# A change to a kernel

A Trainium2 kernel in raw Bass. Each change is traced through the code before it is run; then its result is given, and at the end why.

## The inputs

From the reference program:

~~~python
kernel_name = 'mk_flamingo_gated_d2_seqx_r8_c0b0f7'
~~~

The reference program's inputs, by name, type and shape:

~~~text
x: float32 [64, 64, 256]
ctx_512: float32 [64, 64, 64]
g_xattn: float32 [2]
g_ffn: float32 [2]
L0_ffn_gate_w: float32 [64, 256]
L0_ffn_gu_w: float32 [64, 128, 256]
L0_ffn_dp_w: float32 [64, 256, 64]
L0_ffn_sh_gate_w: float32 [64, 256]
L0_ffn_sh_up_w: float32 [64, 256]
L0_ffn_sh_down_w: float32 [256, 64]
L0_ffn_sh_gate1_w: float32 [1, 256]
L1_xattn_Wc: float32 [256, 256]
L1_xattn_bc: float32 [256]
L1_ffn_w_fc: float32 [1024, 256]
L1_ffn_w_proj: float32 [256, 1024]
~~~

## The kernel

This version passes the check below. Parts that the changes do not touch are left out, as marked.

~~~python
import numpy as np
import concourse.bass as bass
from concourse import mybir
ALU = mybir.AluOpType
ACT = mybir.ActivationFunctionType
AX = mybir.AxisListType
F32 = mybir.dt.float32
F16 = mybir.dt.float16
BF16 = mybir.dt.bfloat16
RMAX = bass.bass_isa.ReduceOp.max
P = 128
B, S, H = 64, 64, 256
C = 64
NT = B * S // P
G = 4
E, I = 64, 64
NPAIR = E // 2
CH = 512
NCH = B * S // CH
TPC = CH // P
KT = H // P
FF = 1024
NF = FF // P
PW = KT * 2 * P + H
SMW = 4 * 64
EPS = 1e-5
# ... lines 27 to 32 stand in the diff
    for name, width in (("ident", P), ("mask0", 8), ("mask1", 4), ("neg0", 8), ("neg1", 4),
                        ("vmask0", 4 * C), ("vmask1", 2 * C), ("ones0", 4 * 8), ("ones1", 2 * 4)):
        out[name] = (at, width)
        at += width
    return out, at
def const_table():
    cols, width = const_columns()
# ... lines 40 to 45 left out
    for layer, (nk, d) in enumerate(LAYERS):
# ... lines 47 to 57 left out
def known(t):
    return isinstance(t, int)
def stand_alone(eng, side):
    eng.sem_inc(side, 1)
def inside(t):
# ... lines 63 to 87 stand in the diff
    cols, CW = const_columns()
    x = sb("x", [P, NT, H])
    cst = sb("cst", [P, CW])
    region = sb("region", [P, NPAIR * PW * 2], F16)
    WH = region[:, 0:NPAIR * PW].rearrange("p (n w) -> p n w", w=PW)
    WL = region[:, NPAIR * PW:2 * NPAIR * PW].rearrange("p (n w) -> p n w", w=PW)
# ... lines 94 to 97 left out
    tg = sb("tg", [P, 4])
    neghalf = sb("neghalf", [P, 1])
    epsilon = sb("epsilon", [P, 1])
    small_h = sb("small_h", [P, KT, SMW], F16)
# ... lines 102 to 112 stand in the diff
        n = int(np.prod(shape))
        size = 4 if dt == F32 else 2
        a = used[0]
        used[0] += -(-n * size // 64) * 16
        assert used[0] <= arena_bytes // 4, used[0] * 4
        v = arena[:, a:a + -(-n * size // 4)]
        if dt != F32:
            v = v.bitcast(dt)
        if len(shape) == 2:
            v = v.rearrange("p (a b) -> p a b", b=shape[1])
        if len(shape) == 3:
            v = v.rearrange("p (a b c) -> p a b c", b=shape[1], c=shape[2])
        if len(shape) == 4:
            v = v.rearrange("p (a b c d) -> p a b c d", b=shape[1], c=shape[2], d=shape[3])
        return v
    W0 = C + 8
    XG = [carve([G, C + W0]) for _ in range(2)]
# ... lines 130 to 133 left out
    VD = [carve([2, 4 * W0]) for _ in range(2)]
    EX = [carve([512]) for _ in range(4)]
    PVS = carve([G, P])
    RC = carve([G, 8])
    ON = [carve([H]) for _ in range(2)]
    ont_at = used[0]
# ... lines 140 to 145 stand in the diff
    XCH, XCL = carve([KT, CH], F16), carve([KT, CH], F16)
    WNT, WCT = carve([CH], F16), carve([CH], F16)
    LG, MR, EXL, MK, WU = carve([E]), carve([E]), carve([E]), carve([E]), carve([E])
    WD = carve([2, E])
    V8, NV, SU, RI = carve([8]), carve([1]), carve([1]), carve([1])
    SL = [carve([CH]) for _ in range(2)]
    IN = [carve([CH]) for _ in range(2)]
    IH = [carve([CH], F16) for _ in range(3)]
    IL = [carve([CH], F16) for _ in range(3)]
    SG = carve([CH])
# ... lines 156 to 168 stand in the diff
    WP = fr[:, 10240:10240 + NF * H]
# ... lines 170 to 175 stand in the diff
    H8 = [hb[:, 12288 + 4096 * n:12288 + 4096 * (n + 1)].rearrange("p (f t) -> p f t", f=NF) for n in range(2)]
    bank = [nc.alloc_psum_tensor(f"bank{n}", [P, 512], F32) for n in range(8)]
# ... lines 178 to 180 left out
    ident = cv("ident")
    d_small, d_late, d_sel, d_w = (sem(n) for n in ("d_small", "d_late", "d_sel", "d_w"))
# ... lines 183 to 201 stand in the diff
        return x[:, bass.ds(t, 1), :].rearrange("p a h -> p (a h)") if not known(t) else x[:, t, :]
    def attention_shape(layer):
        nk, d = LAYERS[layer]
        return nk, d, nk // 2, C + nk, G * nk * S // 512, nk // 4
    mnames = ("tp_ready", "xt_hi", "xt_ready", "lg_ready", "lg_done", "v8_done", "mr_done", "nv_done", "ex_done", "mk_done",
              "wu_done", "ri_done", "wd_done", "wt_ready", "wt_hi", "wts_ready", "turned",
              "g_ready", "u_ready", "wb_ready", "sl_ready", "ut_done", "in_ready", "ih_ready", "il_ready", "dn_done",
# ... lines 209 to 216 stand in the diff
        def _(sp):
            sp.dma_start(cst[:, :], consts).then_inc(d_small, 16)
            sp.dma_start(x[:, 0:4, :], xv[:, 0:4, :]).then_inc(d_x[0], 16)
            for n, g in enumerate(gates):
                sp.dma_start(gate[:, 2 * n:2 * n + 2], g.rearrange("(a d) -> a d", a=1).to_broadcast([P, 2])).then_inc(d_small, 16)
# ... lines 222 to 239 left out
            sp.wait_ge(A[0]["x_done"], NT)
            sp.wait_ge(wlo_done, NPAIR)
            sp.dma_start(sel.rearrange("p n m -> p (n m)"), sel_in).then_inc(d_sel, 16)
            sp.wait_ge(M["dn_done"], NCH * ST)
            sp.dma_start(wc, wc_in).then_inc(d_late, 16)
# ... lines 245 to 257 stand in the diff
            pool.memset(epsilon[:, :], EPS).then_inc(half_set, 1)
            pool.wait_ge(half_set, 2)
# ... lines 260 to 270 stand in the diff
                vmask, ones = cv(f"vmask{layer}"), cv(f"ones{layer}")
                if layer == 0:
                    pool.wait_ge(d_small, 16 * 3)
                else:
                    pool.wait_ge(M["ft_done"], NT)
                for j in range(2):
                    for b in range(2):
# ... lines 278 to 283 stand in the diff
                        if past(t, 0):
                            pool.wait_ge(a["sc_ready"], (t + 1) * 2 * (nk // 4))
                        if layer == 0 and known(t) and t in (-2, 2):
                            pool.wait_ge(kv_ready, 1 if t < 0 else 2)
                            pool.wait_ge(d_ctx[t > 0], 32)
                        for b in range(2):
                            for dst, keys, m in ((KD1[j], KH, mask), (KD2[j], KL, neg)):
                                pool.tensor_tensor(dst[:, b, 0:nk * S].rearrange("p (k t) -> p k t", k=nk),
                                                   keys[:, bass.ds((t + 2) * 2 + b, 1), :].to_broadcast([P, nk, S]),
                                                   m.unsqueeze(2).to_broadcast([P, nk, S]), ALU.mult).then_inc(a["kd_ready"], 1)
                        if past(t, 0):
                            pool.wait_ge(a["pv_ready"], t + 1)
                        for b in range(2):
# ... lines 297 to 303 stand in the diff
                pool.tensor_tensor(IL[s % 3], IN[s % 2], IH[s % 3], ALU.subtract).then_inc(M["il_ready"], 1)
            for t in range(TPC):
                rstd(t, t % 2, 1)
            def chunk(c, back, ahead):
                for s in range(ST):
                    low(c * ST + s + 1, s)
                    if ahead and s % 8 == 0 and s < NPAIR:
                        i = s // 8
# ... lines 312 to 320 stand in the diff
                if past(c, 2):
# ... lines 322 to 328 stand in the diff
            act.wait_ge(d_small, 16 * 3)
            act.activation(tg[:, :], gate[:, :], ACT.Tanh).then_inc(tanh_done, 1)
            for part, (b0, b1) in enumerate(FIRST):
                act.wait_ge(d_kt[part], 32)
                act.copy(KH[:, b0:b1, :].rearrange("p b t -> p (b t)"), KF[:, b0 * S:b1 * S]).then_inc(kt_hi, 1)
            def attention(layer, a):
                nk, d, npair, w, nmx, nsc = attention_shape(layer)
                def exps(t, j, u):
# ... lines 337 to 341 left out
                    act.activation(EX[(u + (0 if nsc == 2 else 2 * j)) % 4], bank[4 + u % 2][:, :], ACT.Exp,
                                   scale=d ** -0.5).then_inc(a["ex_ready"], 1)
                def step(t, j):
# ... lines 345 to 350 stand in the diff
                    if layer == 0 and inside(t):
                        act.wait_ge(d_w, 16 * (t + 1))
                        act.copy(WH[:, bass.ds(t, 1), :].rearrange("p a w -> p (a w)"), stage[j]).then_inc(whi_done, 1)
                    if inside(t):
# ... lines 355 to 361 left out
                    if inside(t + 1):
                        act.wait_ge(a["t2_ready"], t + 2)
                        act.copy(Q2[1 - j][0:w], bank[1][0:w, :].rearrange("p (g s) -> p g s", g=G)).then_inc(a["q2_ready"], 1)
                    if inside(t):
                        act.wait_ge(a["pv_ready"], t + 1)
                        if past(t, 1):
# ... lines 368 to 374 stand in the diff
                def turn():
                    act.wait_ge(M["tp_ready"], t + 1)
                    act.copy(XNH[:, :, cols_i], bank[7][:, 0:H].rearrange("p (k t) -> p k t", k=KT)).then_inc(M["xt_hi"], 1)
# ... lines 378 to 388 left out
            def chunk(c, back, ahead):
# ... lines 390 to 402 left out
                for s in range(ST):
# ... lines 404 to 409 left out
                    i, at = s // 8, s % 8
# ... lines 411 to 419 left out
                if back:
                    act.wait_ge(M["ft_ready"], c * TPC)
                for k in range(KT):
# ... lines 423 to 458 stand in the diff
            tiles(act, NCH, squares)
        @block.vector
        def _(dve):
# ... lines 462 to 466 left out
            def small_halves():
                dve.wait_ge(d_wsm, 32)
                dve.tensor_copy(small_h[:, :, :].rearrange("p k w -> p (k w)"), smf[:, 0:KT * SMW]).then_inc(sm_hi, 1)
                dve.tensor_copy(shd_h[:, :], smf[0:I, KT * SMW:KT * SMW + H]).then_inc(sm_hi, 1)
                dve.wait_ge(sm_hi, 2)
                dve.tensor_tensor(small_l[:, :, :].rearrange("p k w -> p (k w)"), smf[:, 0:KT * SMW],
# ... lines 473 to 488 stand in the diff
                ln = 0 if layer == 0 else 2
                if layer == 0:
                    low_keys(0)
                    dve.wait_ge(tanh_done, 1)
                else:
                    dve.wait_ge(M["ft_done"], NT)
# ... lines 495 to 499 left out
                def maxima(t, j, u):
                    n = t * nmx + u + 1
                    dve.wait_ge(a["mx_ready"], n)
                    dve.tensor_reduce(XG[j][:, u * gpu:(u + 1) * gpu, 2 * C:C + w],
# ... lines 504 to 509 stand in the diff
                        norm(t + 2, j, ln, [XG[j][:, :, r * C:(r + 1) * C].rearrange("p g (k d) -> p g k d", d=d) for r in range(2)],
                             heads(tile_x(t + 2)))
                    if inside(t - 1):
                        o = bank[7][:, 0:G * w].rearrange("p (g w) -> p g w", g=G)
                        dve.wait_ge(a["ot_ready"], t)
                        dve.reciprocal(RC[:, :, 0:nk], o[:, :, C:w]).then_inc(a["rc_done"], 1)
# ... lines 516 to 532 left out
                        dve.scalar_tensor_tensor(tile_x(t - 1), ON[1 - j], tg[:, 0:1], tile_x(t - 1), ALU.mult, ALU.add).then_inc(a["x_done"], 1)
# ... lines 534 to 540 left out
                    if inside(t + 2):
                        dve.wait_ge(a["q_hi"], t + 3)
                        dve.tensor_tensor(Q1[j][C:P], bank[0][C:P, :].rearrange("p (g s) -> p g s", g=G),
                                          Q1[j][C:P], ALU.subtract).then_inc(a["q_ready"], 1)
                    if inside(t - 1) and layer == 1:
                        dve.wait_ge(a["y_ready"], t)
# ... lines 547 to 556 stand in the diff
            def prep(t, i):
                cols_i = slice(i * P, (i + 1) * P)
                def measure():
                    stats(t, i % 2, 1)
                def normalise():
                    if past(t, 1):
                        dve.wait_ge(M["tp_ready"], t)
                    norm(t, i % 2, 1, [XN], tile_x(t))
# ... lines 565 to 582 left out
                    dve.tensor_tensor(WU, EXL, MK, ALU.mult).then_inc(M["wu_done"], 1)
                    dve.wait_ge(M["wu_done"], 3 * t + 1)
                    dve.tensor_reduce(SU, WU, AX.X, ALU.add).then_inc(M["wu_done"], 1)
# ... lines 586 to 608 left out
            def chunk(c, back, ahead):
                base = c * ST
                for s in range(ST):
# ... lines 612 to 626 left out
                    i, at = s // 8, s % 8
                    if back and at == 2:
                        hand_back((c - 1) * TPC + i)
                    if ahead:
                        if s and at == 0:
                            prep((c + 1) * TPC + i - 1, i - 1)[5]()
                        for part, place in enumerate((0, 1, 4, 5, 6)):
                            if at == place and s < NPAIR:
                                prep((c + 1) * TPC + i, i)[part]()
                if ahead:
                    hand_over(c + 1)
            chunks(dve, chunk)
# ... lines 639 to 707 stand in the diff
            dve.tensor_tensor(FS[:, 21:22], FS[:, 20:21], FS[:, 20:21], ALU.mult).then_inc(F["ams"], 1)
            dve.wait_ge(F["ams"], 6)
            dve.tensor_scalar(FS[:, 20:21], FS[:, 21:22], 1.0 / FP8_MAX, 1e-6, ALU.mult, ALU.max).then_inc(F["ams"], 1)
            dve.wait_ge(F["ams"], 7)
            dve.reciprocal(FS[:, 21:22], FS[:, 20:21]).then_inc(F["ams"], 1)
            dve.tensor_scalar(FS[:, 23:24], FS[:, 20:21], FS[:, 10:11], tg[:, 3:4], ALU.mult, ALU.mult).then_inc(F["ams"], 1)
            dve.wait_ge(F["ams"], 9)
            dve.tensor_scalar(FS[:, 22:23], FS[:, 21:22], GRID, None, ALU.mult).then_inc(F["fs"], 1)
            dve.wait_ge(F["fs"], 1)
            def rounding(c, j):
# ... lines 718 to 728 stand in the diff
            def finish(c):
# ... lines 730 to 738 stand in the diff
        def _(pe):
            def attention(layer, a):
# ... lines 741 to 746 left out
                ln = STAT_BASE[0 if layer == 0 else 2]
                def maxima(t, j, u):
# ... lines 749 to 751 left out
                    for g in range(gpu):
                        for b in range(2):
                            mm = pe.matmul(bank[2 + u % 2][b * S:(b + 1) * S, g * nk * S:(g + 1) * nk * S],
# ... lines 755 to 757 left out
                def scores(t, j, u):
# ... lines 759 to 762 left out
                    for p in range(2):
# ... lines 764 to 766 left out
                        mm = pe.matmul(o, KD2[j][0:w, b, kc], Q2[j][0:w, :, b * S:(b + 1) * S], start=False, stop=True)
                    mm.then_inc(a["sc_ready"], 1)
                def values(t, j, b):
# ... lines 770 to 774 left out
                    for p in range(npair):
                        e = EX[(b * nsc + p // 2 + (0 if nsc == 2 else 2 * j)) % 4]
                        mm = pe.matmul(bank[6][0:w, b * 256:(b + 1) * 256], VD[j][:, b, p * w:(p + 1) * w],
                                       e[:, (p % 2) * 256:(p % 2 + 1) * 256], start=(p == 0), stop=(p == npair - 1))
# ... lines 779 to 784 stand in the diff
                            pe.wait_ge(a["on_ready"], G * (t - 1))
                            if layer == 1:
                                pe.wait_ge(a["y_read"], t - 1)
                        for g in range(G):
                            mm = pe.transpose(bank[7][:, g * w:(g + 1) * w],
# ... lines 790 to 800 left out
                    if inside(t - 1) and layer == 1:
                        pe.wait_ge(a["on_ready"], G * t)
                        for k in range(KT):
                            mm = pe.transpose(bank[7][:, k * P:(k + 1) * P], ON[1 - j][:, k * P:(k + 1) * P], ident)
                        mm.then_inc(a["ont_ready"], 1)
                    if inside(t):
                        for u in range(nsc, 2 * nsc):
                            scores(t, j, u)
                    if inside(t + 1):
# ... lines 810 to 818 stand in the diff
                        mm.then_inc(a["t1_ready"], 1)
                    if inside(t):
                        values(t, j, 0)
                    if inside(t - 1) and layer == 1:
                        pe.wait_ge(a["onts_ready"], t)
                        for k in range(KT):
                            mm = pe.matmul(bank[7][:, 0:H], ONT[1 - j][:, k, :], wc[:, k, :], start=(k == 0), stop=(k == KT - 1))
                        mm.then_inc(a["y_ready"], 1)
                    if inside(t + 1):
# ... lines 828 to 830 left out
                        for g in range(G):
                            mm = pe.transpose(bank[1][0:w, g * P:(g + 1) * P], XG[1 - j][:, g, C:C + w], ident)
                        mm.then_inc(a["t2_ready"], 1)
                    if inside(t):
                        values(t, j, 1)
# ... lines 836 to 846 stand in the diff
                    mm.then_inc(M["tp_ready"], 1)
                def logits():
                    pe.wait_ge(M["xt_ready"], t + 1)
                    n = 0
                    for k in range(KT):
                        for xx, ww in ((XNH, small_h), (XNH, small_l), (XNL, small_h)):
                            mm = pe.matmul(bank[7][:, 0:E], xx[:, k, i * P:(i + 1) * P], ww[:, k, 0:E], start=(n == 0), stop=(n == 3 * KT - 1))
# ... lines 854 to 947 left out
            for i in range(TPC):
                t = (NCH - 1) * TPC + i
                pe.wait_ge(M["ft_done"], t)
                pe.wait_ge(M["dt_ready"], KT * NCH)
                for k in range(KT):
# ... lines 953 to 968 stand in the diff
                for k in range(KT):
                    mm = pe.matmul(bank[f % 4][:, :], WF8[:, k, f * P:(f + 1) * P], X8[:, k, bass.ds(c * CH, CH)],
# ... lines 971 to 985 stand in the diff
                    hidden(c, f, F["r_ready"])
                if past(c, 1):
                    project(c - 1, 1 - j)
            tiles(pe, NCH, first_pass)
            pe.wait_ge(F["hm_done"], NCH * NF)
# ... lines 991 to 1030 left out
~~~

## The check

Each version is built for the chip and then run in the instruction-level simulator with its race detector on. The run must end, and the outputs must be finite and agree with the reference within bounds. A version can fail by a data race, a semaphore race, a deadlock, NaN or inf, wrong values, a read of memory that it has not written, or a refusal by the build. The simulator fills memory that was never written with NaN and refuses most reads of bytes that still belong to an earlier tile. The race detector takes semaphore waits and drains, with what follows from them, as order. Queue order serves between TensorE's matmuls and transposes, except in the row-tile case below; on another engine it does not order a compute instruction's write after an earlier compute instruction's read, whatever the distance. It also counts as data races, when nothing orders them, two engines on one PSUM bank and 32-partition quadrant, reads included; two matmuls from different row tiles of one tiling mode into one bank and quadrant; and two Pool instructions in which different Q7 cores both read or both write the same 16 partitions, the cores being counted from each operand's start partition. A wait on an engine's compute instruction covers its earlier compute instructions. Most reads of SBUF or PSUM bytes last written under another tensor's name are refused, padding included.

## Change 1, to the kernel above

~~~diff
--- before.py
+++ after.py
@@ -27,6 +27,7 @@
 FP8_MAX = 448.0
 GRID = float(2 ** 20)
 FLOOR = 1.5 * 2.0 ** 14
+LAST = (NT, NT + 2)
 LAYERS = ((8, 8), (4, 16))
 def const_columns():
     at, out = 0, {}
@@ -63,25 +64,27 @@
     return not known(t) or 0 <= t < NT
 def past(t, n):
     return not known(t) or t >= n
-def sweep(eng, step):
+def sweep(eng, step, last):
     for t in range(-3, 4):
         step(t, t % 2)
     with eng.Fori(4, NT - 5, 2) as t:
         step(t, 0)
         step(t + 1, 1)
-    for t in range(NT - 4, NT + 1):
+    for t in range(NT - 4, last + 1):
         step(t, t % 2)
 def chunks(eng, body):
     body(0, False, True)
     with eng.Fori(1, NCH - 1) as c:
         body(c, True, True)
     body(NCH - 1, True, False)
-def tiles(eng, n, body):
+def tiles(eng, n, body, tail=0):
     body(0, 0)
     body(1, 1)
-    with eng.Fori(2, n - 1, 2) as t:
+    with eng.Fori(2, n - tail - 1, 2) as t:
         body(t, 0)
         body(t + 1, 1)
+    for t in range(n - tail, n):
+        body(t, t % 2)
 def flamingo_block(nc, x_in, ctx, ctxT, gates, consts, sel_in, wpairs, wsmall, wshdown, wc_in, bc_in, wfc_in, wproj_in, out):
     sb = lambda name, shape, dt=F32: nc.alloc_sbuf_tensor(name, shape, dt)
     sem = nc.alloc_semaphore
@@ -102,11 +105,12 @@
     small_l = sb("small_l", [P, KT, SMW], F16)
     shd_h = sb("shd_h", [I, H], F16)
     shd_l = sb("shd_l", [I, H], F16)
-    st = sb("st", [P, 2, 6])
-    mv = sb("mv", [P, 2, 2])
-    ve = sb("ve", [P, 2, 1])
-    rs = sb("rs", [P, 2, 1])
-    arena_bytes = 42 * 1024
+    AM, HM, FS = sb("AM", [P, NT]), sb("HM", [P, NCH * NF]), sb("FS", [P, 24])
+    st = sb("st", [P, 4, 6])
+    mv = sb("mv", [P, 4, 2])
+    ve = sb("ve", [P, 4, 1])
+    rs = sb("rs", [P, 4, 1])
+    arena_bytes = 41 * 1024 + 512
     arena = sb("arena", [P, arena_bytes // 4])
     used = [0]
     def carve(shape, dt=F32):
@@ -140,6 +144,7 @@
     stage = [carve([PW]) for _ in range(2)]
     used[0] = ont_at
     ONT = [carve([KT, P]) for _ in range(2)]
+    XD = [carve([H]) for _ in range(2)]
     used[0] = 0
     XN = carve([H])
     XNH, XNL = carve([KT, CH], F16), carve([KT, CH], F16)
@@ -156,13 +161,10 @@
     DT = carve([KT, CH])
     sel = carve([NPAIR, P], F16)
     used[0] = 0
-    R = [carve([CH]) for _ in range(2)]
-    HS = [carve([CH]) for _ in range(2)]
-    CC = [carve([2 * CH]) for _ in range(2)]
-    UU = [carve([2 * CH]) for _ in range(2)]
-    XD = [carve([H]) for _ in range(2)]
-    YO = [carve([H]) for _ in range(2)]
-    AM, AP1, HM, FS = carve([NT]), carve([4]), carve([NCH * NF]), carve([24])
+    R, HS, CC, UU = ([carve([CH]) for _ in range(4)] for _ in range(4))
+    YO = [carve([H]) for _ in range(TPC)]
+    CX = [arena[:, n * 2 * CH:(n + 1) * 2 * CH] for n in range(2)]
+    UX = [arena[:, n * 2 * CH:(n + 1) * 2 * CH] for n in range(2, 4)]
     fr = region[:, :].bitcast(F32)
     XF = fr[:, 0:KT * NT * P].rearrange("p (k n) -> p k n", k=KT)
     WF = fr[:, 8192:8192 + KT * FF]
@@ -170,6 +172,7 @@
     wc = fr[:, 22528:23040].rearrange("p (k h) -> p k h", k=KT)
     bc, bcg = fr[:, 23040:23296], fr[:, 23296:23552]
     hb = region[:, 24576:].bitcast(BF16)
+    CW8, UW8 = ([fr[:, 12288 + 1024 * n:12288 + 1024 * (n + 1)] for n in (2 * m, 2 * m + 1)] for m in range(2))
     X8 = hb[:, 0:KT * NT * P].rearrange("p (k n) -> p k n", k=KT)
     WF8 = hb[:, 8192:8192 + KT * FF].rearrange("p (k f) -> p k f", k=KT)
     WP8 = hb[:, 10240:10240 + NF * H].rearrange("p (f h) -> p f h", f=NF)
@@ -183,19 +186,22 @@
     d_x, d_kt, d_ctx = ([sem(f"{n}{part}") for part in range(2)] for n in ("d_x", "d_kt", "d_ctx"))
     FIRST = ((0, 8), (8, B))
     d_wsm, d_wf, d_wp = (sem(n) for n in ("d_wsm", "d_wf", "d_wp"))
-    stored = [sem("stored0"), sem("stored1")]
+    stored = [sem(f"stored{i}") for i in range(TPC)]
     kt_hi, kv_ready, kv_ones, tanh_done = sem("kt_hi"), sem("kv_ready"), sem("kv_ones"), sem("tanh_done")
     whi_done, wlo_done = sem("whi_done"), sem("wlo_done")
     sm_hi, sm_ready, bcg_done, half_set = sem("sm_hi"), sem("sm_ready"), sem("bcg_done"), sem("half_set")
     side_v, side_s = sem("side_vector"), sem("side_sync")
-    ln_stats, ln_mv, ln_ve, ln_rs, ln_twice, ln_out = (sem(n) for n in ("ln_stats", "ln_mv", "ln_ve", "ln_rs", "ln_twice", "ln_out"))
+    lnames = ("stats", "mv", "ve", "rs", "twice", "out")
+    LNA = {n: sem("ln_" + n) for n in lnames}
+    LND = {n: sem("lnd_" + n) for n in lnames}
     names = ("t1_ready", "q_hi", "q_ready", "kd_ready", "vd_set", "vd_ready", "mx_ready", "mx_done", "t2_ready", "q2_ready",
              "sc_ready", "ex_ready", "pv_ready", "pvs_ready", "ot_ready", "rc_done", "rg_done", "on_ready",
              "ont_ready", "onts_ready", "y_ready", "y_read", "x_done")
     A = [{n: sem(f"{n}{layer}") for n in names} for layer in range(2)]
     KF = region[:, NPAIR * PW * 2 - 2 * B * S:].bitcast(F32)
     smf = region[:, NPAIR * PW * 2 - 2 * B * S - 2 * (KT * SMW + H):NPAIR * PW * 2 - 2 * B * S].bitcast(F32)
-    STAT_BASE = [0, NT, 2 * NT, 3 * NT]
+    STAT_BASE = [0, NT, 2 * NT, 0]
+    LNS = [LNA, LNA, LNA, LND]
     xv = x_in.rearrange("(n p) h -> p n h", p=P)
     ov = out.rearrange("(n p) h -> p n h", p=P)
     def tile_x(t):
@@ -209,8 +215,9 @@
               "z_ready", "sg_ready", "dt_ready", "ft_ready", "ft_done")
     M = {n: sem("m_" + n) for n in mnames}
     ST = NPAIR + 1
-    fnames = ("tp_ready", "xf_ready", "am_done", "amx", "ams", "amr", "c_done", "u_done", "x8_ready", "w8_ready", "abs_ready", "hm_done", "hmx",
-              "hr", "fs", "h_ready", "r_ready", "hs_ready", "hc_done", "hu_done", "h8_ready", "y_ready", "y_done", "wamx", "was")
+    fnames = ("tp_ready", "xf_ready", "am_done", "amx", "ams", "abs_ready", "c_done", "u_done", "x8_ready",
+              "wam", "wamx", "was", "wabs", "wc_done", "wu_done", "w8_ready", "hm_done", "hmx",
+              "hr", "fs", "h_ready", "r_ready", "hs_ready", "hc_done", "hu_done", "h8_ready", "y_ready", "y_done")
     F = {n: sem("f_" + n) for n in fnames}
     with nc.Block() as block:
         @block.sync
@@ -245,13 +252,13 @@
             sp.dma_start(bc, bc_in.rearrange("(a d) -> a d", a=1).to_broadcast([P, H])).then_inc(d_late, 16)
             sp.dma_start(WF, wfc_in).then_inc(d_wf, 16)
             sp.dma_start(WP, wproj_in).then_inc(d_wp, 16)
-            with sp.Fori(0, NT - 1, 2) as t:
-                for j in range(2):
-                    sp.wait_ge(F["y_done"], t + j + 1)
+            with sp.Fori(0, NCH) as c:
+                for i in range(TPC):
+                    sp.wait_ge(F["y_done"], c * TPC + i + 1)
                     stand_alone(sp, side_s)
-                    sp.dma_start(ov[:, bass.ds(t + j, 1), :].rearrange("p a h -> p (a h)"), YO[j]).then_inc(stored[j], 16)
-            for j in range(2):
-                sp.wait_ge(stored[j], 16 * (NT // 2))
+                    sp.dma_start(ov[:, bass.ds(c * TPC + i, 1), :].rearrange("p a h -> p (a h)"), YO[i]).then_inc(stored[i], 16)
+            for i in range(TPC):
+                sp.wait_ge(stored[i], 16 * NCH)
         @block.gpsimd
         def _(pool):
             pool.memset(neghalf[:, :], -0.5).then_inc(half_set, 1)
@@ -260,11 +267,11 @@
             pool.memset(KL[C:P, :, :].rearrange("p b t -> p (b t)"), 1.0).then_inc(kv_ones, 1)
             pool.wait_ge(kv_ones, 1)
             def rstd(t, j, layer):
-                n = STAT_BASE[layer] + t + 1
-                pool.wait_ge(ln_mv, n)
-                pool.tensor_tensor(ve[:, j, :], mv[:, j, 1:2], epsilon[:, :], ALU.add).then_inc(ln_ve, 1)
-                pool.wait_ge(ln_ve, n)
-                pool.tensor_tensor(rs[:, j, :], ve[:, j, :], neghalf[:, :], ALU.pow).then_inc(ln_rs, 1)
+                n, l = STAT_BASE[layer] + t + 1, LNS[layer]
+                pool.wait_ge(l["mv"], n)
+                pool.tensor_tensor(ve[:, j, :], mv[:, j, 1:2], epsilon[:, :], ALU.add).then_inc(l["ve"], 1)
+                pool.wait_ge(l["ve"], n)
+                pool.tensor_tensor(rs[:, j, :], ve[:, j, :], neghalf[:, :], ALU.pow).then_inc(l["rs"], 1)
             def attention(layer, a):
                 nk, d, npair, w, _, _ = attention_shape(layer)
                 mask, neg = cv(f"mask{layer}"), cv(f"neg{layer}")
@@ -278,6 +285,11 @@
                         pool.tensor_copy(VD[j][:, b, 0:npair * w].rearrange("p (n w) -> p n w", w=w)[:, :, C:w],
                                          ones.rearrange("p (n k) -> p n k", k=nk)).then_inc(a["vd_set"], 1)
                 def step(t, j):
+                    if layer == 1 and known(t) and t == -2:
+                        pool.wait_ge(F["wam"], 2)
+                        pool.partition_all_reduce(FS[:, 4:6], FS[:, 1:3], P, RMAX).then_inc(F["wamx"], 1)
+                    if layer == 1 and inside(t - 2):
+                        rstd(t - 2, 2 + j, 3)
                     if inside(t + 3):
                         rstd(t + 3, 1 - j, 0 if layer == 0 else 2)
                     if inside(t + 2):
@@ -297,7 +309,7 @@
                             pool.tensor_tensor(VD[j][:, b, 0:npair * w].rearrange("p (n w) -> p n w", w=w)[:, :, 0:C],
                                                V[:, bass.ds((t + 2) * 2 + b, 1), :].to_broadcast([P, npair, C]),
                                                vmask.rearrange("p (n c) -> p n c", c=C), ALU.mult).then_inc(a["vd_ready"], 1)
-                sweep(pool, step)
+                sweep(pool, step, LAST[layer])
             attention(0, A[0])
             def low(n, s):
                 pool.wait_ge(M["ih_ready"], n)
@@ -312,9 +324,13 @@
                         rstd((c + 1) * TPC + i, i % 2, 1)
             chunks(pool, chunk)
             attention(1, A[1])
-            tiles(pool, NT, lambda t, j: rstd(t, j, 3))
-            pool.wait_ge(F["am_done"], NT + 3)
-            pool.partition_all_reduce(FS[:, 3:6], FS[:, 0:3], P, RMAX).then_inc(F["amx"], 1)
+            pool.wait_ge(F["am_done"], NT + 1)
+            pool.partition_all_reduce(FS[:, 3:4], FS[:, 0:1], P, RMAX).then_inc(F["amx"], 1)
+            def rounded_x(c, j):
+                pool.wait_ge(F["u_done"], c + 1)
+                pool.tensor_tensor(X8[:, :, bass.ds(c * CH, CH)], UX[j].rearrange("p (k t) -> p k t", k=KT),
+                                   CX[j].rearrange("p (k t) -> p k t", k=KT), ALU.subtract).then_inc(F["x8_ready"], 1)
+            tiles(pool, NCH, rounded_x)
             pool.wait_ge(F["hr"], 1)
             pool.partition_all_reduce(FS[:, 7:8], FS[:, 6:7], P, RMAX).then_inc(F["hmx"], 1)
             def rounded(c, j):
@@ -322,7 +338,7 @@
                     pool.wait_ge(F["y_ready"], (c - 1) * TPC)
                 for f in range(NF):
                     pool.wait_ge(F["hu_done"], c * NF + f + 1)
-                    pool.tensor_tensor(H8[j][:, f, :], UU[f % 2][:, 0:CH], CC[f % 2][:, 0:CH], ALU.subtract).then_inc(F["h8_ready"], 1)
+                    pool.tensor_tensor(H8[j][:, f, :], UU[f % 4], CC[f % 4], ALU.subtract).then_inc(F["h8_ready"], 1)
             tiles(pool, NCH, rounded)
         @block.scalar
         def _(act):
@@ -345,6 +361,16 @@
                     if inside(t):
                         for u in range(nsc):
                             exps(t, j, u)
+                    if layer == 1 and inside(t - 3):
+                        act.wait_ge(F["tp_ready"], t - 2)
+                        act.copy(XF[:, :, bass.ds((t - 3) * P, P)], bank[0][:, 0:H].rearrange("p (k t) -> p k t", k=KT)).then_inc(F["xf_ready"], 1)
+                    if layer == 1 and known(t) and -1 <= t < 3:
+                        n = t + 1
+                        act.wait_ge(F["was"], 3)
+                        if n >= 2:
+                            act.wait_ge(F["w8_ready"], n - 1)
+                        src = (WF, WP)[n // 2][:, (n % 2) * 2 * CH:(n % 2 + 1) * 2 * CH]
+                        act.activation(CW8[n % 2], src, ACT.Abs, scale=FS[:, 18 + n // 2:19 + n // 2]).then_inc(F["wabs"], 1)
                     if layer == 1 and inside(t - 1):
                         act.wait_ge(a["ont_ready"], t)
                         act.copy(ONT[1 - j], bank[7][:, 0:H].rearrange("p (k t) -> p k t", k=KT)).then_inc(a["onts_ready"], 1)
@@ -368,7 +394,7 @@
                             act.wait_ge(a["ot_ready"], t)
                         act.copy(PVS[0:w].rearrange("p g (b s) -> p g b s", b=2),
                                  bank[6][0:w, :].rearrange("p (b g s) -> p g b s", b=2, g=G)).then_inc(a["pvs_ready"], 1)
-                sweep(act, step)
+                sweep(act, step, LAST[layer])
             attention(0, A[0])
             def prep(t, i):
                 cols_i = slice(i * P, (i + 1) * P)
@@ -423,36 +449,27 @@
                     act.mul(DT[:, k, :], bank[5 + k][:, :], tg[:, 2:3]).then_inc(M["dt_ready"], 1)
             chunks(act, chunk)
             attention(1, A[1])
-            act.wait_ge(A[1]["x_done"], NT)
-            def keep(t, j):
-                act.wait_ge(F["tp_ready"], t + 1)
-                act.copy(XF[:, :, bass.ds(t * P, P)], bank[j][:, 0:H].rearrange("p (k t) -> p k t", k=KT)).then_inc(F["xf_ready"], 1)
-            tiles(act, NT, keep)
             act.wait_ge(F["ams"], 4)
             act.wait_ge(F["xf_ready"], NT)
-            act.wait_ge(d_wf, 16)
-            act.wait_ge(d_wp, 16)
-            todo = [(XF.rearrange("p k n -> p (k n)"), 17, KT * NT * P), (WF, 18, KT * FF), (WP, 19, NF * H)]
-            n = 0
-            for src, at, width in todo:
-                for m in range(width // (2 * CH)):
-                    if n >= 2:
-                        act.wait_ge(F["x8_ready"], n - 1)
-                    act.activation(CC[n % 2], src[:, m * 2 * CH:(m + 1) * 2 * CH], ACT.Abs, scale=FS[:, at:at + 1]).then_inc(F["abs_ready"], 1)
-                    n += 1
+            def magnitudes(c, j):
+                if past(c, 2):
+                    act.wait_ge(F["x8_ready"], c - 1)
+                act.activation(CX[j].rearrange("p (k t) -> p k t", k=KT), XF[:, :, bass.ds(c * CH, CH)], ACT.Abs,
+                               scale=FS[:, 17:18]).then_inc(F["abs_ready"], 1)
+            tiles(act, NCH, magnitudes)
             act.wait_ge(F["fs"], 1)
             def squares(c, j):
                 def square(f):
                     n = c * NF + f
                     act.wait_ge(F["r_ready"], n + 1)
-                    if past(c, 1) or f >= 2:
-                        act.wait_ge(F["hu_done"], n - 1)
-                    act.activation(HS[f % 2], R[f % 2], ACT.Square).then_inc(F["hs_ready"], 1)
+                    if past(c, 1) or f >= 4:
+                        act.wait_ge(F["hu_done"], n - 3)
+                    act.activation(HS[f % 4], R[f % 4], ACT.Square).then_inc(F["hs_ready"], 1)
                 for f in range(NF):
-                    if past(c, 1) or f >= 2:
-                        act.wait_ge(F["hs_ready"], c * NF + f - 1)
+                    if past(c, 1) or f >= 4:
+                        act.wait_ge(F["hs_ready"], c * NF + f - 3)
                     act.wait_ge(F["h_ready"], NCH * NF + c * NF + f + 1)
-                    act.activation(R[f % 2], bank[f % 4][:, :], ACT.Relu, scale=FS[:, 16:17]).then_inc(F["r_ready"], 1)
+                    act.activation(R[f % 4], bank[f % 4][:, :], ACT.Relu, scale=FS[:, 16:17]).then_inc(F["r_ready"], 1)
                     if f:
                         square(f - 1)
                 square(NF - 1)
@@ -473,16 +490,37 @@
                                   small_h[:, :, :].rearrange("p k w -> p (k w)"), ALU.subtract).then_inc(sm_ready, 1)
                 dve.tensor_tensor(shd_l[:, :], smf[0:I, KT * SMW:KT * SMW + H], shd_h[:, :], ALU.subtract).then_inc(sm_ready, 1)
             def stats(t, j, layer):
-                n = STAT_BASE[layer] + t + 1
-                dve.bn_stats(st[:, j, :], tile_x(t)).then_inc(ln_stats, 1)
-                dve.wait_ge(ln_stats, n)
+                n, l = STAT_BASE[layer] + t + 1, LNS[layer]
+                dve.bn_stats(st[:, j, :], tile_x(t)).then_inc(l["stats"], 1)
+                dve.wait_ge(l["stats"], n)
                 stand_alone(dve, side_v)
-                dve.bn_aggr(mv[:, j, :], st[:, j, :]).then_inc(ln_mv, 1)
+                dve.bn_aggr(mv[:, j, :], st[:, j, :]).then_inc(l["mv"], 1)
             def norm(t, j, layer, dst, src):
-                dve.wait_ge(ln_rs, STAT_BASE[layer] + t + 1)
+                l = LNS[layer]
+                dve.wait_ge(l["rs"], STAT_BASE[layer] + t + 1)
                 for d in dst[:-1]:
-                    dve.tensor_scalar(d, src, mv[:, j, 0:1], rs[:, j, :], ALU.subtract, ALU.mult).then_inc(ln_twice, 1)
-                dve.tensor_scalar(dst[-1], src, mv[:, j, 0:1], rs[:, j, :], ALU.subtract, ALU.mult).then_inc(ln_out, 1)
+                    dve.tensor_scalar(d, src, mv[:, j, 0:1], rs[:, j, :], ALU.subtract, ALU.mult).then_inc(l["twice"], 1)
+                dve.tensor_scalar(dst[-1], src, mv[:, j, 0:1], rs[:, j, :], ALU.subtract, ALU.mult).then_inc(l["out"], 1)
+            def biggest(dst, src, done):
+                dve.tensor_reduce(dst, src, AX.X, ALU.max, apply_absolute_value=True).then_inc(done, 1)
+            def weight_scales(t):
+                if t == -3:
+                    dve.wait_ge(d_wf, 16)
+                    biggest(FS[:, 1:2], WF, F["wam"])
+                    dve.wait_ge(d_wp, 16)
+                    biggest(FS[:, 2:3], WP, F["wam"])
+                else:
+                    dve.wait_ge(F["wamx"], 1)
+                    dve.tensor_scalar(FS[:, 9:11], FS[:, 4:6], 1.0 / FP8_MAX, 1e-6, ALU.mult, ALU.max).then_inc(F["was"], 1)
+                    dve.wait_ge(F["was"], 1)
+                    dve.reciprocal(FS[:, 12:14], FS[:, 9:11]).then_inc(F["was"], 1)
+                    dve.wait_ge(F["was"], 2)
+                    dve.tensor_scalar(FS[:, 18:20], FS[:, 12:14], GRID, None, ALU.mult).then_inc(F["was"], 1)
+            def quantise(src, inv, cc, uu, n, kind):
+                dve.wait_ge(F[{"w": "wabs", "": "abs_ready"}[kind]], n + 1)
+                dve.tensor_scalar(cc, cc, FLOOR, None, ALU.max).then_inc(F[kind + "c_done"], 1)
+                dve.wait_ge(F[kind + "c_done"], n + 1)
+                dve.scalar_tensor_tensor(uu, src, inv, cc, ALU.mult, ALU.add).then_inc(F[kind + "u_done"], 1)
             def attention(layer, a):
                 nk, d, npair, w, nmx, nsc = attention_shape(layer)
                 gpu = G // nmx
@@ -504,6 +542,10 @@
                                       bank[2 + u % 2][:, :].rearrange("p (g k t) -> p g k t", g=gpu, t=S),
                                       AX.X, ALU.max).then_inc(a["mx_done"], 1)
                 def step(t, j):
+                    if layer == 1 and inside(t - 2):
+                        stats(t - 2, 2 + j, 3)
+                    if layer == 1 and known(t) and t in (-3, -1):
+                        weight_scales(t)
                     if inside(t + 2):
                         if past(t, 0):
                             dve.wait_ge(a["t2_ready"], t + 1)
@@ -547,10 +589,22 @@
                         dve.scalar_tensor_tensor(tile_x(t - 1), bank[7][:, 0:H], tg[:, 1:2], tile_x(t - 1), ALU.mult, ALU.add).then_inc(a["y_read"], 1)
                         dve.wait_ge(a["y_read"], t)
                         dve.tensor_tensor(tile_x(t - 1), tile_x(t - 1), bcg, ALU.add).then_inc(a["x_done"], 1)
+                    if layer == 1 and inside(t - 2):
+                        if past(t, 4):
+                            dve.wait_ge(F["tp_ready"], t - 3)
+                        norm(t - 2, 2 + j, 3, [XD[j]], tile_x(t - 2))
+                        dve.wait_ge(LND["out"], t - 1)
+                        dve.tensor_reduce(AM[:, bass.ds(t - 2, 1)], XD[j], AX.X, ALU.max, apply_absolute_value=True).then_inc(F["am_done"], 1)
+                    if layer == 1 and known(t) and 0 <= t < 4:
+                        src = (WF, WP)[t // 2][:, (t % 2) * 2 * CH:(t % 2 + 1) * 2 * CH]
+                        dst = (WF8, WP8)[t // 2].rearrange("p k f -> p (k f)")[:, (t % 2) * 2 * CH:(t % 2 + 1) * 2 * CH]
+                        quantise(src, FS[:, 12 + t // 2:13 + t // 2], CW8[t % 2], UW8[t % 2], t, "w")
+                        dve.wait_ge(F["wu_done"], t + 1)
+                        dve.tensor_tensor(dst, UW8[t % 2], CW8[t % 2], ALU.subtract).then_inc(F["w8_ready"], 1)
                     if layer == 0 and known(t) and t == 0:
                         low_keys(1)
                         small_halves()
-                sweep(dve, step)
+                sweep(dve, step, LAST[layer])
             attention(0, A[0])
             dve.wait_ge(A[0]["x_done"], NT)
             dve.wait_ge(wlo_done, NPAIR)
@@ -639,69 +693,31 @@
             for i in range(TPC):
                 hand_back((NCH - 1) * TPC + i)
             attention(1, A[1])
-            def biggest(dst, src):
-                dve.tensor_reduce(dst, src, AX.X, ALU.max, apply_absolute_value=True).then_inc(F["am_done"], 1)
-            dve.wait_ge(A[1]["x_done"], NT)
-            def normalise(t, j):
-                if past(t, 2):
-                    dve.wait_ge(F["tp_ready"], t - 1)
-                norm(t, j, 3, [XD[j]], tile_x(t))
-                dve.wait_ge(ln_out, STAT_BASE[3] + t + 1)
-                dve.tensor_reduce(AM[:, bass.ds(t, 1)], XD[j], AX.X, ALU.max, apply_absolute_value=True).then_inc(F["am_done"], 1)
-            stats(0, 0, 3)
-            stats(1, 1, 3)
-            normalise(0, 0)
-            stats(2, 0, 3)
-            normalise(1, 1)
-            stats(3, 1, 3)
-            normalise(2, 0)
-            with dve.Fori(3, NT - 2, 2) as t:
-                stats(t + 1, 0, 3)
-                normalise(t, 1)
-                stats(t + 2, 1, 3)
-                normalise(t + 1, 0)
-            normalise(NT - 1, 1)
             dve.wait_ge(F["am_done"], NT)
-            biggest(FS[:, 0:1], AM)
-            dve.wait_ge(d_wf, 16)
-            biggest(FS[:, 1:2], WF)
-            dve.wait_ge(d_wp, 16)
-            biggest(FS[:, 2:3], WP)
+            biggest(FS[:, 0:1], AM[:, :], F["am_done"])
             dve.wait_ge(F["amx"], 1)
-            dve.tensor_scalar(FS[:, 8:11], FS[:, 3:6], 1.0 / FP8_MAX, 1e-6, ALU.mult, ALU.max).then_inc(F["ams"], 1)
+            dve.tensor_scalar(FS[:, 8:9], FS[:, 3:4], 1.0 / FP8_MAX, 1e-6, ALU.mult, ALU.max).then_inc(F["ams"], 1)
             dve.wait_ge(F["ams"], 1)
-            dve.reciprocal(FS[:, 11:14], FS[:, 8:11]).then_inc(F["ams"], 1)
+            dve.reciprocal(FS[:, 11:12], FS[:, 8:9]).then_inc(F["ams"], 1)
             dve.wait_ge(F["ams"], 2)
-            dve.tensor_scalar(FS[:, 17:20], FS[:, 11:14], GRID, None, ALU.mult).then_inc(F["ams"], 1)
+            dve.tensor_scalar(FS[:, 17:18], FS[:, 11:12], GRID, None, ALU.mult).then_inc(F["ams"], 1)
             dve.tensor_tensor(FS[:, 16:17], FS[:, 8:9], FS[:, 9:10], ALU.mult).then_inc(F["ams"], 1)
             dve.wait_ge(F["ams"], 4)
-            def quantise(dst, src, inv, n):
-                cc, uu = CC[n % 2], UU[n % 2]
-                dve.wait_ge(F["abs_ready"], n + 1)
-                dve.tensor_scalar(cc, cc, FLOOR, None, ALU.max).then_inc(F["c_done"], 1)
-                dve.wait_ge(F["c_done"], n + 1)
-                dve.scalar_tensor_tensor(uu, src, inv, cc, ALU.mult, ALU.add).then_inc(F["u_done"], 1)
-                dve.wait_ge(F["u_done"], n + 1)
-                dve.tensor_tensor(dst, uu, cc, ALU.subtract).then_inc(F["x8_ready"], 1)
-            dve.wait_ge(F["xf_ready"], NT)
-            XFf = XF.rearrange("p k n -> p (k n)")
-            X8f = X8.rearrange("p k n -> p (k n)")
-            for n in range(KT * NT * P // (2 * CH)):
-                sl = slice(n * 2 * CH, (n + 1) * 2 * CH)
-                quantise(X8f[:, sl], XFf[:, sl], FS[:, 11:12], n)
-            nq = KT * NT * P // (2 * CH)
-            for k, (dst, src) in enumerate(((WF8, WF), (WP8, WP))):
-                for m in range(2):
-                    sl = slice(m * 2 * CH, (m + 1) * 2 * CH)
-                    quantise(dst.rearrange("p k f -> p (k f)")[:, sl], src[:, sl], FS[:, 12 + k:13 + k], nq)
-                    nq += 1
-            def largest(c, j):
+            def round_x(c, j):
+                both = lambda ap: ap.rearrange("p (k t) -> p k t", k=KT)
+                if past(c, 2):
+                    dve.wait_ge(F["x8_ready"], c - 1)
+                quantise(XF[:, :, bass.ds(c * CH, CH)], FS[:, 11:12], both(CX[j]), both(UX[j]), c, "")
+            def first_pass(c, j):
+                if not known(c) or c + 1 < NCH:
+                    round_x(c + 1, 1 - j)
                 for f in range(NF):
                     dve.wait_ge(F["h_ready"], c * NF + f + 1)
                     dve.tensor_reduce(HM[:, bass.ds(c * NF + f, 1)], bank[f % 4][:, :], AX.X, ALU.max).then_inc(F["hm_done"], 1)
-            tiles(dve, NCH, largest)
+            round_x(0, 0)
+            tiles(dve, NCH, first_pass, 2)
             dve.wait_ge(F["hm_done"], NCH * NF)
-            dve.tensor_reduce(FS[:, 6:7], HM, AX.X, ALU.max).then_inc(F["hr"], 1)
+            dve.tensor_reduce(FS[:, 6:7], HM[:, :], AX.X, ALU.max).then_inc(F["hr"], 1)
             dve.wait_ge(F["hmx"], 1)
             dve.tensor_scalar(FS[:, 20:21], FS[:, 7:8], 0.0, FS[:, 16:17], ALU.max, ALU.mult).then_inc(F["ams"], 1)
             dve.wait_ge(F["ams"], 5)
@@ -718,11 +734,11 @@
                 for f in range(NF):
                     n = c * NF + f
                     dve.wait_ge(F["hs_ready"], n + 1)
-                    if past(c, 1) or f >= 2:
-                        dve.wait_ge(F["h8_ready"], n - 1)
-                    dve.tensor_scalar(CC[f % 2][:, 0:CH], HS[f % 2], FS[:, 22:23], FLOOR, ALU.mult, ALU.max).then_inc(F["hc_done"], 1)
+                    if past(c, 1) or f >= 4:
+                        dve.wait_ge(F["h8_ready"], n - 3)
+                    dve.tensor_scalar(CC[f % 4], HS[f % 4], FS[:, 22:23], FLOOR, ALU.mult, ALU.max).then_inc(F["hc_done"], 1)
                     dve.wait_ge(F["hc_done"], n + 1)
-                    dve.scalar_tensor_tensor(UU[f % 2][:, 0:CH], HS[f % 2], FS[:, 21:22], CC[f % 2][:, 0:CH],
+                    dve.scalar_tensor_tensor(UU[f % 4], HS[f % 4], FS[:, 21:22], CC[f % 4],
                                              ALU.mult, ALU.add).then_inc(F["hu_done"], 1)
                 if past(c, 1):
                     finish(c - 1)
@@ -730,9 +746,9 @@
                 for i in range(TPC):
                     n = c * TPC + i
                     dve.wait_ge(F["y_ready"], n + 1)
-                    if past(c, 1) or i >= 2:
-                        dve.wait_ge(stored[i % 2], 16 * (c * (TPC // 2) + i // 2))
-                    dve.scalar_tensor_tensor(YO[i % 2], bank[4 + i % 2][:, 0:H], FS[:, 23:24], tile_x(n), ALU.mult, ALU.add).then_inc(F["y_done"], 1)
+                    if past(c, 1):
+                        dve.wait_ge(stored[i], 16 * c)
+                    dve.scalar_tensor_tensor(YO[i], bank[4 + i][:, 0:H], FS[:, 23:24], tile_x(n), ALU.mult, ALU.add).then_inc(F["y_done"], 1)
             tiles(dve, NCH, rounding)
             finish(NCH - 1)
         @block.tensor
@@ -779,6 +795,12 @@
                     if b == 1:
                         mm.then_inc(a["pv_ready"], 1)
                 def step(t, j):
+                    if layer == 1 and inside(t - 3):
+                        pe.wait_ge(LND["out"], t - 2)
+                        pe.wait_ge(a["q_ready"], min(t + 2, NT) if known(t) else t + 2)
+                        for k in range(KT):
+                            mm = pe.transpose(bank[0][:, k * P:(k + 1) * P], XD[1 - j][:, k * P:(k + 1) * P], ident)
+                        mm.then_inc(F["tp_ready"], 1)
                     if inside(t - 1):
                         pe.wait_ge(a["pvs_ready"], t)
                         if past(t, 2):
@@ -810,9 +832,11 @@
                         for u in range(nmx // 2, nmx):
                             maxima(t + 1, 1 - j, u)
                     if inside(t + 2):
-                        pe.wait_ge(ln_out, ln + t + 3)
+                        pe.wait_ge(LNA["out"], ln + t + 3)
                         if past(t, -1):
                             pe.wait_ge(a["q_ready"], t + 2)
+                        if layer == 1 and past(t, 3):
+                            pe.wait_ge(F["xf_ready"], t - 2)
                         for g in range(G):
                             mm = pe.transpose(bank[0][:, g * P:(g + 1) * P],
                                               XG[j][:, g, 0:2 * C], ident)
@@ -836,11 +860,11 @@
                 if layer == 1:
                     pe.wait_ge(d_late, 16 * 2)
                 pe.wait_ge(A[layer]["vd_set"], 4)
-                sweep(pe, step)
+                sweep(pe, step, LAST[layer])
             attention(0, A[0])
             def prep(t, i):
                 def turn(after):
-                    pe.wait_ge(ln_out, STAT_BASE[1] + t + 1)
+                    pe.wait_ge(LNA["out"], STAT_BASE[1] + t + 1)
                     after()
                     for k in range(KT):
                         mm = pe.transpose(bank[7][:, k * P:(k + 1) * P], XN[:, k * P:(k + 1) * P], ident)
@@ -953,16 +977,7 @@
                     mm = pe.transpose(bank[7][:, k * P:(k + 1) * P], DT[:, k, i * P:(i + 1) * P], ident)
                 mm.then_inc(M["ft_ready"], 1)
             attention(1, A[1])
-            pe.wait_ge(A[1]["x_done"], NT)
-            def turn_x(t, j):
-                pe.wait_ge(ln_out, STAT_BASE[3] + t + 1)
-                if past(t, 2):
-                    pe.wait_ge(F["xf_ready"], t - 1)
-                for k in range(KT):
-                    mm = pe.transpose(bank[j][:, k * P:(k + 1) * P], XD[j][:, k * P:(k + 1) * P], ident)
-                mm.then_inc(F["tp_ready"], 1)
-            tiles(pe, NT, turn_x)
-            pe.wait_ge(F["x8_ready"], KT * NT * P // (2 * CH) + 4)
+            pe.wait_ge(F["w8_ready"], 4)
             def hidden(c, f, free):
                 if past(c, 1) or f >= 4:
                     pe.wait_ge(free, c * NF + f - 3)
@@ -971,15 +986,16 @@
                                    start=(k == 0), stop=(k == KT - 1))
                 mm.then_inc(F["h_ready"], 1)
             def first_pass(c, j):
+                pe.wait_ge(F["x8_ready"], c + 1)
                 for f in range(NF):
                     hidden(c, f, F["hm_done"])
             def project(c, j):
                 pe.wait_ge(F["h8_ready"], (c + 1) * NF)
                 for i in range(TPC):
-                    if past(c, 1) or i >= 2:
-                        pe.wait_ge(F["y_done"], c * TPC + i - 1)
+                    if past(c, 1):
+                        pe.wait_ge(F["y_done"], c * TPC + i - 3)
                     for f in range(NF):
-                        mm = pe.matmul(bank[4 + i % 2][:, 0:H], H8[j][:, f, i * P:(i + 1) * P], WP8[:, f, :], start=(f == 0), stop=(f == NF - 1))
+                        mm = pe.matmul(bank[4 + i][:, 0:H], H8[j][:, f, i * P:(i + 1) * P], WP8[:, f, :], start=(f == 0), stop=(f == NF - 1))
                     mm.then_inc(F["y_ready"], 1)
             def second_pass(c, j):
                 for f in range(NF):
~~~

### Trace

1. The diff in order.
- `LAST`, `sweep(..., last)`: the layer 1 sweep now ends at t = 34, the layer 0 sweep at 32. `tiles` gains `tail`.
- AM, HM and FS become tensors of their own. st, mv, ve and rs grow to four slots. The arena shrinks by 512 bytes.
- XD is carved after ONT. R, HS, CC and UU get four slots and YO four. CX and UX alias the arena. CW8 and UW8 alias X8's bytes in region.
- `stored` has four semaphores. LND is a second set of layer norm semaphores, with base 0. F gets new names.
- SP stores four tiles per chunk. Pool gets a weight all-reduce, `rstd(t - 2, 2 + j, 3)` and `rounded_x`.
- ACT gets XF copies from bank 0, CW8 magnitudes, `magnitudes` and four-slot `squares`.
- DVE gets `weight_scales`, stats and norm of tile t-2, weight rounding and `round_x`. PE gets XD transposes into bank 0, an `xf_ready` wait, and `project` over banks 4 to 7.

2. Space. The middle arena set, in floats: 256 + 2048 + 512 + 320 + 128 + 64 + 2048 + 1536 + 512 + 1024 + 2048 = 10496, against 42496 / 4 = 10624. It fits. The last set is 16·512 + 4·256 = 9216. XD ends 1024 floats past `ont_at`, where stage already took 1536. The first set's other sizes are partly left out, as are some SBUF tensors.

3. Do the region aliases collide? CW8 and UW8 cover floats 12288 to 16384, exactly X8. WF8 starts at 16384, WP8 at 17408, H8 at 18432 and wc at 22528. X8 is first written after `u_done`, a DVE instruction later than the last `w8_ready` one, so the weight scratch is finished. The old WL data there is dead: ACT's `was` wait follows `wamx`, `wam`, `d_wf` and SP's `dn_done` wait.

4. Weight path. DVE step -3 gives wam 2, Pool step -2 gives wamx 1, and DVE step -1 gives was 3. ACT at t = -1 to 2 makes n = 0 to 3, and DVE consumes n at t = 0 to 3. For n = 2, ACT waits w8_ready 1, from DVE step 0. UW8[0]'s second write comes after `wabs` 3, which carries that wait, so the earlier read is ordered. The weight all-reduce in Pool step -2 needs only DVE step -3, so no cycle forms.

5. Does stats(t-2) read x with no wait on the write? Tile t-2 gets its `x_done` write in DVE step t-1. At t = 2 the write is in step 1, and step 1 then waits `wc_done` 2 and `wu_done` 2, of later DVE instructions. For t ≥ 3, step t-1 ends with `dve.wait_ge(LND["out"], ...)` on a norm issued after the write. At t = 33, step 32 still runs norm(30). These waits cover the write.

6. The new norm buffers. mv[2+j] is rewritten after DVE waited rs, which follows Pool's read. Pool rewrites rs after an mv that follows the older norm. XD[j] at step t waits `tp_ready` t-3 (tile t-4), and AM's read two steps back is covered by the following step's LND out wait. PE step t reads XD[1-j], which is what DVE step t-1 wrote. Parity agrees.

7. Can Pool's early wait stall everything? Pool step t waits on DVE's start of step t. DVE step t-1 needs Pool work of step t-1 or earlier: norm(t+1) uses rs from Pool step t-2. No cycle appears in the printed lines.

8. Bank 0 now has two users. In a middle trip, t = 10:
- PE waits LND out 8 and `q_ready` 12, so tile 11's query has left bank 0. It transposes tile 7, giving tp_ready 8.
- ACT waits tp_ready 8 and copies, giving xf_ready 8.
- PE's query transposes then wait `F["xf_ready"], t - 2` = 8. That protects the copy.

First trip, t = 3: xf_ready 1 is waited under `past(t, 3)`.

9. What protects the copy where `inside(t + 2)` is false, from t = 30? The next bank 0 write is then the next step's XD transpose, whose waits are only `LND["out"], t - 2` and `q_ready` 32.
- At t = 30, 31 and 32, `inside(t - 1)` holds, so PE later in the step waits `onts_ready` t. In ACT's step the ONT copy follows the XF copy, so that wait covers it. Steps 31, 32 and 33 are therefore ordered.
- At t = 33, `inside(32)` is false. PE waits LND out 31, transposes tile 30 into bank 0, and increments tp_ready to 31. None of `inside(t - 1)`, `inside(t)`, `inside(t + 1)` or `inside(t + 2)` holds, so nothing printed is left for PE to wait on.
- At t = 34, PE waits LND out 32 and q_ready 32, then transposes tile 31 into bank 0, columns 0 to 256.

10. Does LND out 32 carry ACT's copy of tile 30? It comes from DVE step 33's norm(31). That waits `tp_ready` 30 (PE step 32) and LND rs 32, from Pool's `rstd(31, ...)`, which waits LND mv 32 from DVE's own stats. Neither DVE nor Pool waits on `xf_ready` or on any ACT instruction of step 33. The copy waits tp_ready 31, after PE step 33. So ACT's read of bank 0 in step 33 and PE's write in step 34 have no order. They share bank, quadrants and bytes. The Trainium skill's page on PSUM says that a TensorE write and a ScalarE access to one bank and quadrant must be guarded by a semaphore, since the chip does not arbitrate. Tile 30 could also be lost from XF. Some lines of PE's step are left out, but they are unchanged and were written for a sweep that ended at 32.

11. The rest, briefly.
- `first_pass`, tail 2: the loop gives c = 2 to 5, then 6 and 7; round_x reaches 7 in trip 6. CX and UX are freed through `x8_ready` c-1.
- Pool waits am_done 33, and DVE makes 32 + 1. The `ams` counts stay at 4, then 5 to 9.
- Four-slot waits: hs_ready n-3, hu_done n-3 and h8_ready n-3 each name item n-4. `project` waits y_done 4c+i-3, the previous chunk's bank 4+i. YO[i] waits stored[i] at 16c.
- R over CX and HS over UX: `fs` follows hmx, which follows all of `rounded_x`.

12. Weighing. The counts and aliases elsewhere hold. The fault is at the sweep's end: PE's step 34 transposes overwrite bank 0 with no wait on ACT's copy from step 33. It is missing on every schedule as an order, and comes before any output is compared. The forecast is a data race on bank 0.

Verdict before the run: it fails with a data race (chance of passing: 10 in 100).

### Result

The version failed with a data race.

~~~text
PsumBankConflict: PSUM bank conflict (core 0): PE WRITE(bank0) and the earlier Activation READ(bank0) both use PSUM bank 0, partitions 0-31, and nothing orders them: the earlier instruction is Activation instruction #1134 and engine PE is only synchronized with Activation instructions through #1133.
Prior Instruction I-2384 : ACT TensorCopy wait:S[f_tp_ready]>=31 out=[dt.float32@region_set+3840:[[24576, 128], [4096, 2], [1, 128]]] in=[dt.float32@bank0_set:[[512, 128], [1, 256]]]  update:S[f_xf_ready]++1
Current Instruction I-9478 :  PE Matmult wait:S[q_ready1]>=32 out=[dt.float32@bank0_set:[[512, 128], [1, 128]]] in=[dt.float32@cst_set:[[576, 128], [1, 128]], dt.float32@arena_set+9184:[[10624, 128], [1, 128]]] start_tensor_calc=True stop_tensor_calc=True is_transpose=True tile_size=(128, 128) tile_position=(0, 0) 
~~~

## Trying a fix

Steps 9 and 10 found it: the ACT read is tile 30's XF copy (`f_tp_ready` 31, Activation #1134), and the PE write is step 34's transpose after `q_ready1` 32. PE needs `xf_ready` t - 3 before each `XD` transpose, where every later write starts.

~~~diff
--- before.py
+++ after.py
@@ -798,4 +798,6 @@
                     if layer == 1 and inside(t - 3):
                         pe.wait_ge(LND["out"], t - 2)
+                        if past(t, 4):
+                            pe.wait_ge(F["xf_ready"], t - 3)
                         pe.wait_ge(a["q_ready"], min(t + 2, NT) if known(t) else t + 2)
                         for k in range(KT):
~~~

At t = 34 the wait is for 31, exactly tile 30's copy. At t = 4 it is for 1. The copy belongs to ACT's previous step and needs PE's `tp_ready` t - 3 from that step, so no cycle appears. After the sweep, `first_pass` is ordered behind the last copy through `x8_ready`, `abs_ready` and `xf_ready` 32. No space changes. The remaining risk is a later fault in the reworked quantisation or output phases, which the stop may have hidden. Chance of passing: 82 in 100.

The patched version passed the check.

The pass confirms that the wait orders step 34's write after the copy of tile 30; the patched version was not run on a chip. It cures the fault and gives up no part of the change: through t = 33 other waits already give this order. "where every later write starts" is too wide: `bank[0]` is also written by the query transposes and by `hidden`, which are ordered through `xf_ready` t - 2 and `x8_ready`.

## Why change 1 failed

The check's rule decides: PE and ACT on one PSUM bank and quadrant need an order, reads included. The Trainium skill's PSUM page agrees, so a chip could collide or lose tile 30 (not run). Before the change, `turn_x` alternated two banks after the sweep and waited `pe.wait_ge(F["xf_ready"], t - 1)` before reusing one. The change dropped that wait and kept one only under `if inside(t + 2):`.

The trace in hindsight. The first forecast was right, and steps 9 and 10 decided it: they follow the waits past the end of `inside(t + 2)` and find that step 33 leaves PE nothing that covers the copy. The failing run confirms that the left-out PE lines add no such wait in steps 33 and 34. The patched version's pass shows that the rest of the change passes this check; steps 2 and 7 rested partly on lines left out.

To carry over. When a software-pipelined sweep is lengthened and a PSUM bank gains a second user, list the waits that free the bank in each of the last steps, where the `inside` guards switch them off one by one.
